# A change to a kernel

A Trainium2 kernel in raw Bass. Each change is traced through the code before it is run; then its result is given, and at the end why.

## The inputs

From the reference program:

~~~python
kernel_name = 'mk_conv_seq_d1_conv_nchw512_b19259'
_drawn_inputs = setup_inputs
def setup_inputs(seed: int = 0):
    np.random.seed(seed)
    _w = jnp.asarray
    def _rec_inputs():
        import jax
        import jax.numpy as jnp
        _gk = jax.random.key(seed)
        x = 7.22e-05 + 1 * jax.random.normal(jax.random.fold_in(_gk, 1), (16, 512, 32, 32), jnp.float32)
        return x
    x = _rec_inputs()
    def _L0_conv_setup():
        import jax, jax.numpy as jnp
        import numpy as np
        C = 512
        NUM_HEADS = 8
        HEAD_DIM = C // NUM_HEADS
        GROUPS = 32
        EPS = 1e-05
        def _group_norm(x, w, b):
            N, Cc, H, W = x.shape
            xg = x.reshape(N, GROUPS, Cc // GROUPS, H, W)
            mean = xg.mean(axis=(2, 3, 4), keepdims=True)
            var = xg.var(axis=(2, 3, 4), keepdims=True)
            xg = (xg - mean) * jax.lax.rsqrt(var + EPS)
            return xg.reshape(N, Cc, H, W) * w[None, :, None, None] + b[None, :, None, None]
        key = jax.random.key(seed)
        ks = jax.random.split(key, 7)
        N, H, W = (16, 32, 32)
        x = jax.random.normal(ks[0], (N, C, H, W), dtype=jnp.float32)
        norm_w = jax.random.normal(ks[1], (C,), dtype=jnp.float32) * 0.02 + 1.0
        norm_b = jax.random.normal(ks[2], (C,), dtype=jnp.float32) * 0.02
        qkv_w = jax.random.normal(ks[3], (3 * C, C), dtype=jnp.float32) * (1.0 / np.sqrt(C))
        qkv_b = jax.random.normal(ks[4], (3 * C,), dtype=jnp.float32) * 0.02
        proj_w = jax.random.normal(ks[5], (C, C), dtype=jnp.float32) * (1.0 / np.sqrt(C))
        proj_b = jax.random.normal(ks[6], (C,), dtype=jnp.float32) * 0.02
        return {'x': x, 'norm_w': norm_w, 'norm_b': norm_b, 'qkv_w': qkv_w, 'qkv_b': qkv_b, 'proj_w': proj_w, 'proj_b': proj_b}
    _L0_conv_all = _L0_conv_setup()
    _L0_conv_in = {k: v for k, v in _L0_conv_all.items() if k in ('norm_w', 'norm_b', 'qkv_w', 'qkv_b', 'proj_w', 'proj_b', )}
    del _L0_conv_all
    return {
        "x": x,
        "L0_conv_norm_w": _L0_conv_in["norm_w"],
        "L0_conv_norm_b": _L0_conv_in["norm_b"],
        "L0_conv_qkv_w": _L0_conv_in["qkv_w"],
        "L0_conv_qkv_b": _L0_conv_in["qkv_b"],
        "L0_conv_proj_w": _L0_conv_in["proj_w"],
        "L0_conv_proj_b": _L0_conv_in["proj_b"],
    }
def setup_inputs(seed=0):
    import zlib
    import numpy as np
    out = dict(_drawn_inputs(seed))
    spreads = {}
    factors = {'L0_conv_norm_w': 8.0,
     'L0_conv_qkv_b': 2.894,
     'L0_conv_proj_b': 21.776,
     'L0_conv_norm_b': 2.891}
    for name, (base, spread) in spreads.items():
        noise = np.random.default_rng([zlib.crc32(name.encode()), seed]).standard_normal(out[name].shape)
        drawn = base * np.exp(spread * noise) if base else spread * noise
        out[name] = jnp.asarray(drawn.astype(out[name].dtype))
    for name, factor in factors.items():
        out[name] = (out[name] * factor).astype(out[name].dtype)
    return out
~~~

## The kernel

This version passes the check below. Parts that the changes do not touch are left out, as marked.

~~~python
from contextlib import ExitStack
import concourse.bass as bass
from concourse import mybir
N_IMG, C, S = 16, 512, 1024
HEADS, D = 8, 64
P128 = 128
KT = C // P128
PAIRS = HEADS // 2
ST = S // P128
TILES = 2 * ST
GRP = 8
GW = 256
HALF = 512
EPS = 1e-5
SCALE = D ** -0.5
CHUNKS = 6
COLUMN = (1, 2, 0)
FIRST = (0, 1, 4, 5, 2, 3)
PIECES = 4
PROJ = 2 * KT
RES = 2
WRING = 2
BLOCKS = 3 * PAIRS + KT
WSTAGE = 8
LAST = N_IMG - 1
QKV_SLOTS = [b + 2 * c for b in (1, 13, 29, 45) for c in range(CHUNKS)]
VT_SLOTS = [b + 7 + 2 * j for b in (1, 13, 29, 45) for j in range(PIECES)]
PROJ_SLOTS = [25, 27, 41, 43, 57, 59, 61, 63]
PROJ_SLOTS_LAST = [25, 27, 41, 43, 45, 47, 49, 51]
STAT_SLOTS = [7, 9, 11, 13]
GN_MEAN_SLOT, GN_VAR_SLOT = 18, 28
NORM_SLOTS = [31, 33, 35, 41]
H_SLOTS = [40, 41, 42, 43]
X_SLOTS = {12: 2, 37: 3}
A_HI_SLOTS = [0, 1, 2, 8]
A_HI_SLOTS_LAST = [53, 55, 57]
PREP_SLOTS = [1, 3, 5, 7, 9, 11, 13, 15]
def found(slots, q):
    return slots.index(q) if q in slots else None
def qkv_at(q, has_next):
    j = found(QKV_SLOTS, q)
    return None if j is None or (j >= 18 and not has_next) else (j // CHUNKS + 1, j % CHUNKS)
def proj_at(q, has_prev, has_next):
    return found(PROJ_SLOTS if has_next else PROJ_SLOTS_LAST, q) if has_prev else None
def a_hi_at(q, has_prev, has_next):
    if has_prev and q in A_HI_SLOTS:
        return A_HI_SLOTS.index(q) - PAIRS
    return None if has_next else found(A_HI_SLOTS_LAST, q)
def vt_at(q, has_next):
    j = found(VT_SLOTS, q)
    return None if j is None or (j >= 12 and not has_next) else (j // PIECES + 1, j % PIECES)
def block_list(has_prev, has_next):
    out = []
    for q in range(PAIRS * TILES):
        if (j := qkv_at(q, has_next)) is not None and j[1] % 2 == 0:
            out.append(("qkv", j[0], j[1] // 2))
        if (c := proj_at(q, has_prev, has_next)) is not None and c % 2 == 0:
            out.append(("proj", c // 2))
    return out
def block_use(n, local):
    if isinstance(n, int) and n == 0:
        return local % WRING, local // WRING + 1
    return local % WRING, n * (BLOCKS // WRING) - KT // WRING + local // WRING + 1
def build(nc, x, wqkvT, bqkv, wpT, bp, gnw, gnb, ident_in, avg_in, out):
    fp32, f32r = mybir.dt.float32, mybir.dt.float32r
    ACT = mybir.ActivationFunctionType
    ALU = mybir.AluOpType
    AX = mybir.AxisListType.X
    w_scr = nc.dram_tensor("w_scr", [3 * PAIRS + KT, P128, 2 * KT * P128], fp32, kind="Internal").ap()
    r_scr = nc.dram_tensor("r_scr", [2, 2, S], fp32, kind="Internal").ap()
    with ExitStack() as ctx:
        def sb(name, shape, dt=fp32):
            return ctx.enter_context(nc.sbuf_tensor(name, shape, dt))
        def sem(name):
            return ctx.enter_context(nc.semaphore(name))
        h_hi = sb("h_hi", [P128, KT, S], f32r)
        h_lo = sb("h_lo", [P128, KT, S], f32r)
        w_ring = sb("w_ring", [P128, WRING, 2, KT, P128], f32r)
        Q = sb("Q", [P128, 2, 2, S], f32r)
        K = sb("K", [P128, 2, 2, 2, S], f32r)
        V = sb("V", [P128, 2, ST, 2, 2 * D], f32r)
        pt_hi = sb("pt_hi", [P128, 2, ST, GW], f32r)
        pt_lo = sb("pt_lo", [P128, 2, ST, GW], f32r)
        prob = sb("prob", [P128, 2, S])
        a_hi = sb("a_hi", [P128, KT, S], f32r)
        a_lo = sb("a_lo", [P128, KT, S], f32r)
        x_t = sb("x_t", [P128, 2, S])
        U = sb("U", [P128, PAIRS, S])
        R = sb("R", [P128, S])
        v32 = sb("v32", [P128, S])
        kq32 = sb("kq32", [P128, 2, HALF])
        o_tmp = sb("o_tmp", [P128, GW])
        res = sb("res", [P128, RES, HALF])
        ident = sb("ident", [P128, P128])
        avg = sb("avg", [P128, P128])
        b_qkv = sb("b_qkv", [P128, 3 * PAIRS])
        b_p = sb("b_p", [P128, KT])
        gn_w = sb("gn_w", [P128, KT])
        gn_b = sb("gn_b", [P128, KT])
        nmax = sb("nmax", [P128, 2])
        rsum = sb("rsum", [P128, 2, TILES])
        rcp = sb("rcp", [P128, TILES])
        rT = sb("rT", [TILES, P128])
        bn6 = sb("bn6", [P128, KT, 2, 6])
        gsum = sb("gsum", [P128, KT])
        gdev4 = sb("gdev4", [P128, KT, 4])
        gmean = sb("gmean", [P128, KT])
        gdev = sb("gdev", [P128, KT])
        gvar = sb("gvar", [P128, KT])
        grs = sb("grs", [P128, KT])
        m_half = sb("m_half", [P128, KT])
        one = sb("one", [P128, 1])
        gn_a = sb("gn_a", [P128, KT])
        gn_c = sb("gn_c", [P128, KT])
        ps_s = ctx.enter_context(nc.psum_tensor("ps_s", [P128, 2, S], fp32))
        ps_t = ctx.enter_context(nc.psum_tensor("ps_t", [P128, S], fp32))
        ps_o = ctx.enter_context(nc.psum_tensor("ps_o", [P128, HALF], fp32))
        ps_f = ctx.enter_context(nc.psum_tensor("ps_f", [P128, HALF], fp32))
        scores_done = sem("scores_done")
        ptrans_done = sem("ptrans_done")
        pv_done = sem("pv_done")
        qkv_done = sem("qkv_done")
        vtrans_done = sem("vtrans_done")
        proj_done = sem("proj_done")
        rtrans_done = sem("rtrans_done")
        gavg_done = sem("gavg_done")
        exp_done = sem("exp_done")
        pt_hi_done = sem("pt_hi_done")
        qkv32_done = sem("qkv32_done")
        v_hi_done = sem("v_hi_done")
        o_copy_done = sem("o_copy_done")
        a_hi_done = sem("a_hi_done")
        h_hi_done = sem("h_hi_done")
        w_hi_done = sem("w_hi_done")
        max_done = sem("max_done")
        pt_lo_done = sem("pt_lo_done")
        v_lo_done = sem("v_lo_done")
        o_add_done = sem("o_add_done")
        rcp_done = sem("rcp_done")
        rcopy_done = sem("rcopy_done")
        stat_done = sem("stat_done")
        gn_read = sem("gn_read")
        gn_done = sem("gn_done")
        h32_done = sem("h32_done")
        res_done = sem("res_done")
        w_lo_done = sem("w_lo_done")
        bias_done = sem("bias_done")
        dve_step = sem("dve_step")
        root_done = sem("root_done")
        kq_hi_done = sem("kq_hi_done")
        split_done = sem("split_done")
        mul_done = sem("mul_done")
        a_lo_done = sem("a_lo_done")
        h_lo_done = sem("h_lo_done")
        half_set = sem("half_set")
        const_in = sem("const_in")
        w_raw_in = [sem(f"w_raw_in{i}") for i in range(WSTAGE)]
        w_stored = [sem(f"w_stored{i}") for i in range(WSTAGE)]
        w_in = [sem(f"w_in{i}") for i in range(WRING)]
        k_copied = sem("k_copied")
        q_moved = [sem(f"q_moved{i}") for i in range(2)]
        x_in = [sem(f"x_in{i}") for i in range(KT)]
        r_out = sem("r_out")
        r_in = sem("r_in")
        res_in = [sem(f"res_in{i}") for i in range(RES)]
        last_w_in = sem("last_w_in")
        last_res_in = [sem(f"last_res_in{i}") for i in range(KT)]
        last_out = sem("last_out")
        res_out = [sem(f"res_out{i}") for i in range(RES)]
        block = ctx.enter_context(nc.Block())
        last_use = BLOCKS * N_IMG - KT - 3
        def over_images(eng, body):
            body(0, False, True)
            with eng.Fori(1, LAST) as n:
                body(n, True, True)
            body(LAST, True, False)
        def w_stage(b):
            return (a_hi, a_lo)[b // KT % 2][:, b % KT, :]
        def ps_t_half(half):
            return ps_t[:, half * HALF:(half + 1) * HALF].rearrange("p (t s) -> p t s", s=P128)
        def pt_half(pt, i, half):
            return pt[:, i // 2 % 2, half * ST // 2:(half + 1) * ST // 2, (i % 2) * P128:(i % 2 + 1) * P128]
        def first_bank(c):
            return ps_s[:, c // 2, c % 2 * HALF:(c % 2 + 1) * HALF] if c < 4 else ps_t[:, (c - 4) * HALF:(c - 3) * HALF]
        def last_bank(c):
            if c < 4:
                return ps_s[:, c // 2, c % 2 * HALF:(c % 2 + 1) * HALF]
            return (ps_t[:, 0:HALF], ps_t[:, HALF:], ps_f[:], ps_o[:])[c - 4]
        def last_res(m):
            return (x_t[:, 0, :], x_t[:, 1, :], v32[:], kq32[:].rearrange("p a s -> p (a s)"))[m]
        def last_w(m, wh, k):
            if m < WRING:
                return w_ring[:, (last_use + m) % WRING, wh, k, :]
            return K[:, 0, m - WRING, wh, k * P128:(k + 1) * P128]
        def w_raw(b):
            place = b if b < 2 else 2 + (b - 2) % 4
            return U[:, place // 2, place % 2 * HALF:(place % 2 + 1) * HALF]
        def w_block(kind):
            return 3 * (kind[1] % PAIRS) + kind[2] if kind[0] == "qkv" else 3 * PAIRS + kind[1]
        def x_home(k):
            return (x_t[:, 0, :], x_t[:, 1, :], U[:, PAIRS - 1, :], R[:])[k]
        def stat_tile(use):
            return (use + 2) % KT
        def x_loads(m, k):
            return 2 * m + 1 if k < 2 else m + 1
        def block_freed(eng, n, kind):
            if kind[0] == "qkv":
                eng.wait_ge(qkv_done, (n * PAIRS + kind[1]) * CHUNKS + 2 * (kind[2] + 1))
            else:
                eng.wait_ge(proj_done, (n - 1) * PROJ + 2 * (kind[1] + 1))
        @block.sync
        def _(sp):
            def load_stat(m, use):
                k = stat_tile(use)
                src = x.rearrange("n c s -> (n c) s")[bass.ds(m * C + k * P128, P128), :]
                if use < 2:
                    sp.wait_ge(h_lo_done, KT * m - KT + use + 1)
                else:
                    sp.wait_ge(stat_done, KT * m + use - 1)
                sp.dma_start(x_t[:, use % 2, :], src).then_inc(x_in[use % 2], 16)
            def load_x(m, k):
                sp.dma_start(x_home(k), x[m, k * P128:(k + 1) * P128, :]).then_inc(x_in[k], 16)
            def load_raw(b):
                if b >= 6:
                    sp.wait_ge(w_lo_done, b - 3)
                if b < 3 * PAIRS:
                    col = COLUMN[b % 3] * C + b // 3 * P128
                    src = wqkvT[:, col:col + P128]
                else:
                    m = b - 3 * PAIRS
                    src = wpT[:, m * P128:(m + 1) * P128]
                sp.dma_start(w_raw(b).rearrange("p (k o) -> p k o", k=KT),
                             src.rearrange("(k p) o -> p k o", p=P128)).then_inc(w_raw_in[b % WSTAGE], 16)
            def store_w(b):
                sp.wait_ge(w_hi_done, b + 1)
                sp.wait_ge(w_lo_done, b + 1)
                sp.dma_start(w_scr[b], w_stage(b).bitcast(fp32)).then_inc(w_stored[b % WSTAGE], 16)
            def load_w(b, slot):
                sp.dma_start(w_ring[:, slot].rearrange("p a k o -> p (a k o)").bitcast(fp32), w_scr[b]).then_inc(w_in[slot], 16)
            def copy_k(P, par, half):
                sp.wait_ge(split_done, P * 4 + 1 + half)
                cols = slice(half * HALF, (half + 1) * HALF)
                sp.dma_start(K[D:P128, par, 0, :, cols].bitcast(fp32), K[0:D, par, 0, :, cols].bitcast(fp32)).then_inc(k_copied, 16)
                sp.dma_start(K[0:D, par, 1, :, cols].bitcast(fp32), K[D:P128, par, 1, :, cols].bitcast(fp32)).then_inc(k_copied, 16)
            def move_q(P, par, half):
                sp.wait_ge(split_done, P * 4 + 3 + half)
                cols = slice(half * HALF, (half + 1) * HALF)
                sp.dma_start(Q[D:P128, par, 0, cols].bitcast(fp32), kq32[0:D, half, :]).then_inc(q_moved[half], 16)
                sp.dma_start(Q[0:D, par, 1, cols].bitcast(fp32), kq32[D:P128, half, :]).then_inc(q_moved[half], 16)
            def spread_r(P, par):
                sp.wait_ge(rcopy_done, P + 1)
                sp.dma_start(r_scr[par].rearrange("h (t s) -> (h t) s", s=P128), rT[:]).then_inc(r_out, 16)
                sp.wait_ge(r_out, (P + 1) * 16)
                sp.dma_start(R[0:D, :], r_scr[par, 0:1, :].broadcast_to((D, S))).then_inc(r_in, 16)
                sp.dma_start(R[D:P128, :], r_scr[par, 1:2, :].broadcast_to((D, S))).then_inc(r_in, 16)
            def res_use(m, c):
                return c % RES, m * (PROJ // RES) + c // RES + 1
            def load_res(m, c):
                s, uses = res_use(m, c)
                if c >= RES:
                    sp.wait_ge(res_out[s], (uses - 1) * 16)
                mt, half = c // 2, c % 2
                sp.dma_start(res[:, s, :], x[m, mt * P128:(mt + 1) * P128, half * HALF:(half + 1) * HALF]
                             ).then_inc(res_in[s], 16)
            def store_res(m, c):
                s, _ = res_use(m, c)
                mt, half = c // 2, c % 2
                sp.wait_ge(res_done, m * PROJ + c + 1)
                sp.dma_start(out[m, mt * P128:(mt + 1) * P128, half * HALF:(half + 1) * HALF], res[:, s, :]
                             ).then_inc(res_out[s], 16)
            for k in range(KT):
                load_x(0, k)
            sp.dma_start(ident[:], ident_in).then_inc(const_in, 16)
            sp.dma_start(avg[:], avg_in).then_inc(const_in, 16)
            sp.dma_start(b_qkv[:], bqkv).then_inc(const_in, 16)
            sp.dma_start(b_p[:], bp).then_inc(const_in, 16)
            sp.dma_start(gn_w[:], gnw).then_inc(const_in, 16)
            sp.dma_start(gn_b[:], gnb).then_inc(const_in, 16)
            for b in range(6):
                load_raw(b)
            for b in range(WSTAGE):
                store_w(b)
                if b + 6 < WSTAGE:
                    load_raw(b + 6)
            for t in range(WRING):
                b = w_block(("qkv", 1, t))
                sp.wait_ge(w_stored[b], 16)
                load_w(b, t)
            for half in range(2):
                copy_k(0, 0, half)
            for half in range(2):
                move_q(0, 0, half)
            def body(n, has_prev, has_next):
                blocks = block_list(has_prev, has_next)
                following = ([("qkv", 1, 0), ("qkv", 1, 1)] if has_next else [("proj", 0), ("proj", 1)])
                blocks_from = blocks + following
                def load_after(local):
                    block_freed(sp, n, blocks[local])
                    nxt = local + WRING
                    if nxt < len(blocks):
                        slot = block_use(n, nxt)[0]
                    elif has_next:
                        slot = block_use(n + 1, nxt - len(blocks))[0]
                    else:
                        slot = (last_use + nxt - len(blocks)) % WRING
                    b = w_block(blocks_from[nxt])
                    if not has_prev:
                        sp.wait_ge(w_stored[b % WSTAGE], 16 * (b // WSTAGE + 1))
                    load_w(b, slot)
                for q in range(PAIRS * TILES):
                    p, i = q // TILES, q % TILES
                    P = n * PAIRS + p
                    if not has_prev and (k := found(PREP_SLOTS, q)) is not None:
                        load_raw(WSTAGE + k)
                    if not has_prev and (k := found(PREP_SLOTS, q - 2)) is not None:
                        store_w(WSTAGE + k)
                    if i == 2 and (p > 0 or has_prev):
                        spread_r(P - 1, (p - 1) % 2)
                    if (j := qkv_at(q - 1, has_next)) is not None and j[1] % 2 == 1:
                        load_after(blocks.index(("qkv", j[0], j[1] // 2)))
                    if (c := proj_at(q - 1, has_prev, has_next)) is not None and c % 2 == 1:
                        load_after(blocks.index(("proj", c // 2)))
                    if (j := qkv_at(q - 2, has_next)) is not None:
                        if j[1] < 2:
                            copy_k(n * PAIRS + j[0], j[0] % 2, j[1])
                        elif j[1] >= 4:
                            move_q(n * PAIRS + j[0], j[0] % 2, j[1] - 4)
                    if (c := proj_at(q - 2, has_prev, has_next)) is not None:
                        store_res(n - 1, c)
                    if (c := proj_at(q + 1, has_prev, has_next)) is not None:
                        load_res(n - 1, c)
                    if has_next:
                        if (k := found(STAT_SLOTS, q + 1)) is not None:
                            load_stat(n + 1, k)
                        if q in X_SLOTS:
                            if X_SLOTS[q] == 3:
                                sp.wait_ge(mul_done, n * PAIRS + 2)
                            elif has_prev:
                                sp.wait_ge(a_lo_done, n * PAIRS)
                            else:
                                sp.wait_ge(h_lo_done, KT)
                            load_x(n + 1, X_SLOTS[q])
                if has_prev and has_next:
                    store_res(n - 1, PROJ - 1)
                    results = n * (16 * PROJ // RES)
                    for s in range(RES):
                        sp.wait_ge(res_out[s], results)
                    load_after(blocks.index(("proj", KT - 1)))
            over_images(sp, body)
            sp.wait_ge(scores_done, (PAIRS * N_IMG - 1) * TILES)
            for m in range(WRING, KT):
                w = w_scr[3 * PAIRS + m].rearrange("p (a s) -> p a s", a=2)
                sp.dma_start(K[:, 0, m - WRING, :, 0:HALF].bitcast(fp32), w).then_inc(last_w_in, 16)
            sp.wait_ge(h_lo_done, KT * N_IMG)
            sp.wait_ge(v_lo_done, PAIRS * N_IMG * PIECES)
            sp.wait_ge(q_moved[0], PAIRS * N_IMG * 32)
            sp.wait_ge(q_moved[1], PAIRS * N_IMG * 32)
            for m in range(KT):
                sp.dma_start(last_res(m), x[LAST, m * P128:(m + 1) * P128, :]).then_inc(last_res_in[m], 16)
            spread_r(PAIRS * N_IMG - 1, 1)
            sp.wait_ge(res_out[0], LAST * (16 * PROJ // RES))
            sp.wait_ge(res_out[1], LAST * (16 * PROJ // RES))
            for c in range(PROJ):
                m, half = c // 2, c % 2
                cols = slice(half * HALF, (half + 1) * HALF)
                sp.wait_ge(res_done, LAST * PROJ + c + 1)
                sp.dma_start(out[LAST, m * P128:(m + 1) * P128, cols], last_res(m)[:, cols]).then_inc(last_out, 16)
            sp.wait_ge(last_out, 16 * PROJ)
        @block.tensor
        def _(pe):
            o_free = [None]
            fill_free = [None]
            def take_fill_bank(freed_by):
                if fill_free[0] is not None:
                    pe.wait_ge(*fill_free[0])
                fill_free[0] = freed_by
            def in_ring(w):
                return lambda wh, k: w_ring[:, w, wh, k, :]
            def in_stage(b):
                return lambda wh, k: w_stage(b)[:, wh * HALF + k * P128:wh * HALF + (k + 1) * P128]
            def three_passes(w, hi, lo, cols, bank=ps_f[:]):
                steps = [(k, wh, mov) for k in range(KT) for wh, mov in ((0, hi), (0, lo), (1, hi))]
                for j, (k, wh, mov) in enumerate(steps):
                    last = nc.tensor.matmul(bank, w(wh, k), mov[:, k, cols], start=(j == 0), stop=(j == len(steps) - 1))
                return last
            def first_chunk(j):
                b, half = FIRST[j] // 2, FIRST[j] % 2
                pe.wait_ge(w_hi_done, b + 1)
                pe.wait_ge(w_lo_done, b + 1)
                three_passes(in_stage(b), h_hi, h_lo, slice(half * HALF, (half + 1) * HALF), first_bank(j)
                             ).then_inc(qkv_done, 1)
            def qkv_chunk(P, c, ring, loads):
                if c % 2 == 0:
                    pe.wait_ge(w_in[ring], loads * 16)
                half = c % 2
                take_fill_bank((qkv32_done, P * CHUNKS + c + 1))
                three_passes(in_ring(ring), h_hi, h_lo, slice(half * HALF, (half + 1) * HALF)).then_inc(qkv_done, 1)
            def h_ready(m):
                pe.wait_ge(h_hi_done, (m + 1) * KT)
                pe.wait_ge(h_lo_done, (m + 1) * KT)
            def proj_chunk(m, c, ring, loads):
                if c == 0:
                    pe.wait_ge(a_hi_done, (m + 1) * PAIRS)
                    pe.wait_ge(a_lo_done, (m + 1) * PAIRS)
                if c % 2 == 0:
                    pe.wait_ge(w_in[ring], loads * 16)
                half = c % 2
                take_fill_bank((res_done, m * PROJ + c + 1))
                three_passes(in_ring(ring), a_hi, a_lo, slice(half * HALF, (half + 1) * HALF)).then_inc(proj_done, 1)
            def group_average(m, step):
                pe.wait_ge(gn_done, 2 * m + 1 + step)
                o_free[0] = (gn_read, 2 * m + 1 + step)
                nc.tensor.matmul(ps_o[:, GW:GW + KT], avg[:], gsum[:], start=True, stop=True).then_inc(gavg_done, 1)
            def transpose_v(P, piece):
                pe.wait_ge(qkv32_done, P * CHUNKS + 3 + piece // 2)
                o_free[0] = (v_lo_done, P * PIECES + piece + 1)
                for j in range(2):
                    t = 2 * piece + j
                    last = nc.tensor.transpose(ps_o[:, GW + j * P128:GW + (j + 1) * P128], v32[:, t * P128:(t + 1) * P128], ident[:])
                last.then_inc(vtrans_done, 1)
            def transpose_p(P, i):
                for half in range(2):
                    if i > 0 or not (isinstance(P, int) and P == 0):
                        pe.wait_ge(pt_lo_done, 2 * (P * TILES + i) - 1 + half)
                    for t in range(half * ST // 2, (half + 1) * ST // 2):
                        cols = slice(t * P128, (t + 1) * P128)
                        last = nc.tensor.transpose(ps_t[:, cols], prob[:, i % 2, cols], ident[:])
                    last.then_inc(ptrans_done, 1)
            def scores(P, par, i):
                if i == 0:
                    pe.wait_ge(k_copied, (P + 1) * 64)
                    pe.wait_ge(q_moved[0], (P + 1) * 32)
                if i == ST // 2:
                    pe.wait_ge(q_moved[1], (P + 1) * 32)
                hd, t = i // ST, i % ST
                for half in range(2):
                    for hl in range(2):
                        last = nc.tensor.matmul(ps_s[:, i % 2, half * HALF:(half + 1) * HALF],
                                                Q[:, par, hd, t * P128:(t + 1) * P128],
                                                K[:, par, hd, hl, half * HALF:(half + 1) * HALF],
                                                start=(hl == 0), stop=(hl == 1))
                last.then_inc(scores_done, 1)
            def pv_group(P, par, g):
                pe.wait_ge(pt_lo_done, 2 * (P * TILES + 2 * g + 2))
                if g == 0:
                    pe.wait_ge(v_lo_done, (P + 1) * PIECES)
                if o_free[0] is not None:
                    pe.wait_ge(*o_free[0])
                    o_free[0] = None
                if g > 0 or not (isinstance(P, int) and P == 0):
                    pe.wait_ge(o_add_done, P * GRP + g)
                for t in range(ST):
                    for j, pt in enumerate((pt_hi, pt_lo)):
                        last = nc.tensor.matmul(ps_o[:, 0:GW], V[:, par, t, g // 4, :], pt[:, g % 2, t, :],
                                                start=(t == 0 and j == 0), stop=(t == ST - 1 and j == 1))
                last.then_inc(pv_done, 1)
            def transpose_r(P):
                pe.wait_ge(rcp_done, P + 1)
                o_free[0] = (rcopy_done, P + 1)
                nc.tensor.transpose(ps_o[0:TILES, GW:GW + P128], rcp[:], ident[:]).then_inc(rtrans_done, 1)
            pe.wait_ge(const_in, 96)
            group_average(0, 0)
            pe.wait_ge(gn_read, 1)
            group_average(0, 1)
            pe.wait_ge(gn_read, 2)
            h_ready(0)
            for j in range(CHUNKS):
                first_chunk(j)
            pe.wait_ge(qkv32_done, CHUNKS)
            transpose_v(0, 0)
            scores(0, 0, 0)
            pe.wait_ge(v_lo_done, 1)
            transpose_v(0, 1)
            scores(0, 0, 1)
            for piece in (2, 3):
                pe.wait_ge(v_lo_done, piece)
                transpose_v(0, piece)
            def body(n, has_prev, has_next):
                fill_free[0] = None
                o_free[0] = (v_lo_done, (n * PAIRS + 1) * PIECES)
                blocks = block_list(has_prev, has_next)
                for q in range(PAIRS * TILES):
                    p, i = q // TILES, q % TILES
                    P = n * PAIRS + p
                    pe.wait_ge(exp_done, P * TILES + i + 1)
                    if i + 2 < TILES:
                        scores(P, p % 2, i + 2)
                    elif p < PAIRS - 1 or has_next:
                        scores(P + 1, (p + 1) % 2, i + 2 - TILES)
                    transpose_p(P, i)
                    if i == 0 and (p > 0 or has_prev):
                        pv_group(P - 1, (p - 1) % 2, GRP - 1)
                        transpose_r(P - 1)
                    if i > 0 and i % 2 == 0:
                        pv_group(P, p % 2, i // 2 - 1)
                    if has_next and q in (GN_MEAN_SLOT, GN_VAR_SLOT):
                        group_average(n + 1, (GN_MEAN_SLOT, GN_VAR_SLOT).index(q))
                    if (j := vt_at(q, has_next)) is not None:
                        transpose_v(n * PAIRS + j[0], j[1])
                    if (j := qkv_at(q, has_next)) is not None:
                        if j == (PAIRS, 0):
                            h_ready(n + 1)
                        qkv_chunk(n * PAIRS + j[0], j[1], *block_use(n, blocks.index(("qkv", j[0], j[1] // 2))))
                    if (c := proj_at(q, has_prev, has_next)) is not None:
                        proj_chunk(n - 1, c, *block_use(n, blocks.index(("proj", c // 2))))
            over_images(pe, body)
            last_pair = PAIRS * N_IMG - 1
            pv_group(last_pair, (PAIRS - 1) % 2, GRP - 1)
            transpose_r(last_pair)
            def last_projection(c, k):
                cols = slice(c % 2 * HALF, (c % 2 + 1) * HALF)
                for wh, mov in ((0, a_hi), (0, a_lo), (1, a_hi)):
                    last = nc.tensor.matmul(last_bank(c), last_w(c // 2, wh, k), mov[:, k, cols],
                                            start=(k == 0 and wh == 0 and mov is a_hi), stop=(k == KT - 1 and wh == 1))
                return last
            pe.wait_ge(a_hi_done, last_pair)
            pe.wait_ge(a_lo_done, last_pair)
            pe.wait_ge(res_done, LAST * PROJ)
            pe.wait_ge(w_in[last_use % WRING], (last_use // WRING + 1) * 16)
            pe.wait_ge(w_in[(last_use + 1) % WRING], ((last_use + 1) // WRING + 1) * 16)
            pe.wait_ge(last_w_in, 32)
            for c in range(PROJ):
                if c == PROJ - 1:
                    pe.wait_ge(o_add_done, PAIRS * N_IMG * GRP)
                    pe.wait_ge(rcopy_done, PAIRS * N_IMG)
                for k in range(KT - 1):
                    last_projection(c, k)
            pe.wait_ge(a_hi_done, last_pair + 1)
            pe.wait_ge(a_lo_done, last_pair + 1)
            for c in range(PROJ):
                last_projection(c, KT - 1).then_inc(proj_done, 1)
        @block.scalar
        def _(act):
            def exp_tile(P, par, i):
                act.wait_ge(max_done, P * TILES + i + 1)
                if i == 0 and not (isinstance(P, int) and P < 2):
                    act.wait_ge(rcp_done, P - 1)
                nc.scalar.activation(prob[:, i % 2, :], ps_s[:, i % 2, :], ACT.Exp, bias=nmax[:, i % 2:i % 2 + 1],
                                     accum_out=rsum[:, par, i:i + 1]).then_inc(exp_done, 1)
            def pt_hi_tile(P, i):
                g = i // 2
                for half in range(2):
                    act.wait_ge(ptrans_done, 2 * (P * TILES + i) + 1 + half)
                    if half == 0 and i % 2 == 0 and (g >= 2 or not (isinstance(P, int) and P == 0)):
                        act.wait_ge(pv_done, P * GRP + g - 1)
                    nc.scalar.copy(pt_half(pt_hi, i, half), ps_t_half(half)).then_inc(pt_hi_done, 1)
            def qkv32(P, p, c, bank=ps_f[:], count=None):
                t, half = c // 2, c % 2
                cols = slice(half * HALF, (half + 1) * HALF)
                b = 3 * p + COLUMN[t]
                act.wait_ge(qkv_done, P * CHUNKS + c + 1 if count is None else count)
                if t == 0 and not (isinstance(P, int) and P == 0):
                    act.wait_ge(q_moved[half], P * 32)
                if t == 2:
                    act.wait_ge(split_done, P * 4 + 1 + half)
                nc.scalar.activation(v32[:, cols] if t == 1 else kq32[:, half, :], bank, ACT.Identity,
                                     bias=b_qkv[:, b:b + 1]).then_inc(qkv32_done, 1)
            def v_hi(P, par, piece):
                act.wait_ge(vtrans_done, P * PIECES + piece + 1)
                dst = V[:, par, 2 * piece:2 * piece + 2].rearrange("p t h c -> p (t h) c")[:, :, 0:D]
                nc.scalar.copy(dst, ps_o[:, GW:2 * GW].rearrange("p (a c) -> p a c", c=D)).then_inc(v_hi_done, 1)
            def o_copy(P, g):
                act.wait_ge(pv_done, P * GRP + g + 1)
                if g // 4 == 0:
                    nc.scalar.copy(o_tmp[0:D, :], ps_o[D:P128, 0:GW]).then_inc(o_copy_done, 1)
                else:
                    nc.scalar.copy(o_tmp[D:P128, :], ps_o[0:D, 0:GW]).then_inc(o_copy_done, 1)
            def a_hi_pair(P, p):
                act.wait_ge(mul_done, P + 1)
                nc.scalar.copy(a_hi[:, p, :], U[:, p, :]).then_inc(a_hi_done, 1)
            def h_hi_tile(m, k):
                act.wait_ge(h32_done, m * KT + k + 1)
                if k == 0 and not (isinstance(m, int) and m == 0):
                    act.wait_ge(qkv_done, m * PAIRS * CHUNKS)
                nc.scalar.copy(h_hi[:, k, :], x_home(k)).then_inc(h_hi_done, 1)
            def w_hi(b):
                act.wait_ge(w_raw_in[b % WSTAGE], 16 * (b // WSTAGE + 1))
                if b >= WSTAGE:
                    act.wait_ge(w_stored[b % WSTAGE], 16 * (b // WSTAGE))
                if WSTAGE <= b < WSTAGE + 3:
                    act.wait_ge(qkv_done, CHUNKS)
                is_q = b < 3 * PAIRS and b % 3 == 2
                nc.scalar.mul(w_stage(b)[:, 0:HALF], w_raw(b), SCALE if is_q else 1.0
                              ).then_inc(w_hi_done, 1)
            for b in range(3):
                w_hi(b)
# ... lines 587 to 590 left out
            act.wait_ge(bias_done, 1)
            for j in range(CHUNKS):
                qkv32(0, 0, FIRST[j], first_bank(j), j + 1)
            v_hi(0, 0, 0)
            v_hi(0, 0, 1)
# ... lines 596 to 598 left out
            def body(n, has_prev, has_next):
                for q in range(PAIRS * TILES):
                    p, i = q // TILES, q % TILES
                    P = n * PAIRS + p
# ... lines 603 to 635 left out
        def _(dve):
            def as32(ap):
                return ap.bitcast(fp32)
            def max_tile(P, i):
                dve.wait_ge(scores_done, P * TILES + i + 1)
                nc.vector.tensor_reduce(nmax[:, i % 2:i % 2 + 1], ps_s[:, i % 2, :], AX, ALU.max,
                                        negate=True).then_inc(max_done, 1)
            def pt_lo_tile(P, i):
                for half in range(2):
                    dve.wait_ge(pt_hi_done, 2 * (P * TILES + i) + 1 + half)
                    nc.vector.tensor_tensor(pt_half(pt_lo, i, half), ps_t_half(half), as32(pt_half(pt_hi, i, half)),
                                            ALU.subtract).then_inc(pt_lo_done, 1)
            def v_lo(P, par, piece):
                dve.wait_ge(v_hi_done, P * PIECES + piece + 1)
                both = V[:, par, 2 * piece:2 * piece + 2].rearrange("p t h c -> p (t h) c")
                nc.vector.tensor_tensor(both[:, :, D:2 * D], ps_o[:, GW:2 * GW].rearrange("p (a c) -> p a c", c=D),
                                        as32(both[:, :, 0:D]), ALU.subtract).then_inc(v_lo_done, 1)
            def o_add(P, p, g):
                dve.wait_ge(o_copy_done, P * GRP + g + 1)
                if g == 0 and not (isinstance(P, int) and P < PAIRS):
                    dve.wait_ge(a_lo_done, P - PAIRS + 1)
                own = slice(0, D) if g // 4 == 0 else slice(D, P128)
                nc.vector.tensor_tensor(U[own, p, (g % 4) * GW:(g % 4 + 1) * GW], ps_o[own, 0:GW], o_tmp[own, :],
                                        ALU.add).then_inc(o_add_done, 1)
            def recip(P, par):
                dve.wait_ge(exp_done, (P + 1) * TILES)
                if not (isinstance(P, int) and P == 0):
                    dve.wait_ge(rtrans_done, P)
                nc.vector.reciprocal(rcp[:], rsum[:, par, :]).then_inc(rcp_done, 1)
            def r_copy(P):
                dve.wait_ge(rtrans_done, P + 1)
                if not (isinstance(P, int) and P == 0):
                    dve.wait_ge(r_out, P * 16)
                    dve.wait_ge(mul_done, P)
                nc.vector.tensor_copy(rT[:], ps_o[0:TILES, GW:GW + P128]).then_inc(rcopy_done, 1)
            steps = [0]
            def link(ins, m, per=24):
                steps[0] += 1
                ins.then_inc(dve_step, 1)
                dve.wait_ge(dve_step, m * per + steps[0])
            GN_LINKS = 3 + 7
            def stats_tile(k, src):
                for half in range(2):
                    ins = nc.vector.bn_stats(bn6[:, k, half, :], src[:, half * HALF:(half + 1) * HALF])
                ins.then_inc(stat_done, 1)
            parts = bn6[:].rearrange("p k h (e f) -> p (k h e) f", f=3)
            means = parts[:, :, 1].rearrange("p (k e) -> p k e", e=4)
            def channel_means(m):
                dve.wait_ge(stat_done, (m + 1) * KT)
                nc.vector.tensor_reduce(gsum[:], means, AX, ALU.add).then_inc(gn_done, 1)
            def deviations(m):
                dve.wait_ge(gavg_done, 2 * m + 1)
                steps[0] = 0
                nc.vector.tensor_scalar(gmean[:], ps_o[:, GW:GW + KT], 0.25, None, ALU.mult).then_inc(gn_read, 1)
                dve.wait_ge(gn_read, 2 * m + 1)
                every = gmean[:].rearrange("p (k o) -> p k o", o=1).broadcast_to((P128, KT, 4))
                link(nc.vector.tensor_tensor(gdev4[:], means, every, ALU.subtract), m, GN_LINKS)
                flat = gdev4[:].rearrange("p k e -> p (k e)")
                link(nc.vector.tensor_tensor(flat, flat, flat, ALU.mult), m, GN_LINKS)
                link(nc.vector.scalar_tensor_tensor(out=flat, in0=parts[:, :, 2], scalar=4.0 / S, in1=flat,
                                                    op0=ALU.mult, op1=ALU.add), m, GN_LINKS)
                nc.vector.tensor_reduce(gsum[:], gdev4[:], AX, ALU.add).then_inc(gn_done, 1)
            def group_variance(m):
                dve.wait_ge(gavg_done, 2 * m + 2)
                nc.vector.tensor_scalar(gvar[:], ps_o[:, GW:GW + KT], 0.25, EPS, ALU.mult, ALU.add).then_inc(gn_read, 1)
            def coefficients(m):
                dve.wait_ge(root_done, m + 1)
                link(nc.vector.tensor_tensor(gvar[:], gvar[:], grs[:], ALU.mult), m, GN_LINKS)
                link(nc.vector.tensor_tensor(gvar[:], gvar[:], grs[:], ALU.mult), m, GN_LINKS)
                link(nc.vector.tensor_scalar(gvar[:], gvar[:], -0.5, 1.5, ALU.mult, ALU.add), m, GN_LINKS)
                link(nc.vector.tensor_tensor(gvar[:], grs[:], gvar[:], ALU.mult), m, GN_LINKS)
                link(nc.vector.tensor_tensor(gn_a[:], gvar[:], gn_w[:], ALU.mult), m, GN_LINKS)
                link(nc.vector.tensor_tensor(gdev[:], gmean[:], gn_a[:], ALU.mult), m, GN_LINKS)
                link(nc.vector.tensor_tensor(gn_c[:], gn_b[:], gdev[:], ALU.subtract), m, GN_LINKS)
            def h32_tile(m, k):
                dve.wait_ge(x_in[k], 16 * x_loads(m, k))
                nc.vector.tensor_scalar(x_home(k), x_home(k), gn_a[:, k:k + 1], gn_c[:, k:k + 1],
                                        ALU.mult, ALU.add).then_inc(h32_done, 1)
            def proj_out(m, c):
                dve.wait_ge(proj_done, m * PROJ + c + 1)
                dve.wait_ge(res_in[c % RES], 16 * (m * (PROJ // RES) + c // RES + 1))
                nc.vector.scalar_tensor_tensor(out=res[:, c % RES, :], in0=ps_f[:], scalar=b_p[:, c // 2:c // 2 + 1],
                                               in1=res[:, c % RES, :], op0=ALU.add, op1=ALU.add).then_inc(res_done, 1)
            def w_lo(b):
                dve.wait_ge(w_hi_done, b + 1)
                hi, lo = w_stage(b)[:, 0:HALF], w_stage(b)[:, HALF:]
                is_q = b < 3 * PAIRS and b % 3 == 2
                nc.vector.scalar_tensor_tensor(out=lo, in0=w_raw(b), scalar=SCALE if is_q else 1.0, in1=as32(hi),
                                               op0=ALU.mult, op1=ALU.subtract).then_inc(w_lo_done, 1)
            def h_lo_first(k):
                dve.wait_ge(h_hi_done, k + 1)
                nc.vector.tensor_tensor(h_lo[:, k, :], x_home(k), as32(h_hi[:, k, :]), ALU.subtract).then_inc(h_lo_done, 1)
            for k in range(KT):
                dve.wait_ge(x_in[k], 16)
# ... lines 730 to 747 left out
            for half in range(2):
                dve.wait_ge(qkv32_done, half + 1)
                cols = slice(half * HALF, (half + 1) * HALF)
                rows = (slice(0, D), slice(D, P128))
                for hd in range(2):
                    last = nc.vector.tensor_copy(K[rows[hd], 0, hd, 0, cols], kq32[rows[hd], half, :])
                last.then_inc(kq_hi_done, 1)
                dve.wait_ge(kq_hi_done, half + 1)
                for hd in range(2):
                    last = nc.vector.tensor_tensor(K[rows[hd], 0, hd, 1, cols], kq32[rows[hd], half, :],
                                                   as32(K[rows[hd], 0, hd, 0, cols]), ALU.subtract)
                last.then_inc(split_done, 1)
            v_lo(0, 0, 0)
# ... lines 761 to 765 left out
            def body(n, has_prev, has_next):
                for q in range(PAIRS * TILES):
                    p, i = q // TILES, q % TILES
                    P = n * PAIRS + p
# ... lines 770 to 816 left out
            for c in range(PROJ):
                m, cols = c // 2, slice(c % 2 * HALF, (c % 2 + 1) * HALF)
                dve.wait_ge(proj_done, LAST * PROJ + c + 1)
                dve.wait_ge(last_res_in[m], 16)
# ... lines 821 to 823 left out
        def _(pool):
            def h_lo_tile(m, k):
                pool.wait_ge(h_hi_done, m * KT + k + 1)
                nc.gpsimd.tensor_tensor(h_lo[:, k, :], x_home(k), h_hi[:, k, :].bitcast(fp32),
                                        ALU.subtract).then_inc(h_lo_done, 1)
                pool.wait_ge(h_lo_done, m * KT + k + 1)
            def split_kq(P, par, c, computed=None):
                t, half = c // 2, c % 2
                cols = slice(half * HALF, (half + 1) * HALF)
                pool.wait_ge(qkv32_done, P * CHUNKS + c + 1 if computed is None else computed)
                rows = (slice(0, D), slice(D, P128))
                hi = [Q[rows[hd], par, hd, cols] if t == 2 else K[rows[hd], par, hd, 0, cols] for hd in range(2)]
                count = P * 4 + (c if c < 2 else c - 2) + 1
                for hd in range(2):
                    ins = nc.gpsimd.tensor_tensor(hi[hd], kq32[rows[hd], half, :], one[rows[hd], :].broadcast_to((D, HALF)),
                                                  ALU.mult)
                ins.then_inc(kq_hi_done, 1)
                pool.wait_ge(kq_hi_done, count)
                for hd in range(2):
                    lo = kq32[rows[hd], half, :] if t == 2 else K[rows[hd], par, hd, 1, cols]
                    ins = nc.gpsimd.tensor_tensor(lo, kq32[rows[hd], half, :], hi[hd].bitcast(fp32), ALU.subtract)
                ins.then_inc(split_done, 1)
                pool.wait_ge(split_done, count)
            def divide_pair(P, p):
                pool.wait_ge(r_in, (P + 1) * 32)
                pool.wait_ge(o_add_done, (P + 1) * GRP)
                nc.gpsimd.tensor_tensor(U[:, p, :], U[:, p, :], R[:], ALU.mult).then_inc(mul_done, 1)
                pool.wait_ge(mul_done, P + 1)
            def a_lo_pair(P, p):
                pool.wait_ge(a_hi_done, P + 1)
                nc.gpsimd.tensor_tensor(a_lo[:, p, :], U[:, p, :], a_hi[:, p, :].bitcast(fp32),
                                        ALU.subtract).then_inc(a_lo_done, 1)
                pool.wait_ge(a_lo_done, P + 1)
            def root(m):
                pool.wait_ge(gn_read, 2 * m + 2)
                nc.gpsimd.tensor_tensor(grs[:], gvar[:], m_half[:], ALU.pow).then_inc(root_done, 1)
                pool.wait_ge(root_done, m + 1)
# ... lines 861 to 865 left out
            for c in (4, 5):
                split_kq(0, 0, c, FIRST.index(c) + 1)
            def body(n, has_prev, has_next):
                for q in range(PAIRS * TILES):
                    p, i = q // TILES, q % TILES
                    P = n * PAIRS + p
# ... lines 872 to 884 left out
def kernel(x, L0_conv_norm_w, L0_conv_norm_b, L0_conv_qkv_w, L0_conv_qkv_b, L0_conv_proj_w, L0_conv_proj_b):
# ... lines 886 to 888 left out
    x, nw, nb, qw, qb, pw, pb = (np.asarray(a) for a in (
        x, L0_conv_norm_w, L0_conv_norm_b, L0_conv_qkv_w, L0_conv_qkv_b, L0_conv_proj_w, L0_conv_proj_b))
    group = C // 32
    arrays = {
        "x": np.ascontiguousarray(x.reshape(N_IMG, C, S)),
# ... lines 894 to 899 left out
        "ident_in": np.eye(P128, dtype=np.float32),
        "avg_in": np.kron(np.eye(P128 // group, dtype=np.float32), np.full((group, group), 1.0 / group, np.float32)),
    }
    nc = bacc.Bacc("TRN2", target_bir_lowering=False, num_devices=1, dynamic_dma_scratch_size=1024)
    aps = [nc.dram_tensor(n, a.shape, mybir.dt.from_np(a.dtype), kind="ExternalInput").ap() for n, a in arrays.items()]
    out = nc.dram_tensor("out", (N_IMG, C, S), mybir.dt.float32, kind="ExternalOutput").ap()
# ... lines 906 to 909 left out
~~~

## The check

Each version is built for the chip and then run in the instruction-level simulator with its race detector on. The run must end, and the outputs must be finite and agree with the reference within bounds. A version can fail by a data race, a semaphore race, a deadlock, NaN or inf, wrong values, a read of memory that it has not written, or a refusal by the build. The simulator fills memory that was never written with NaN and refuses most reads of bytes that still belong to an earlier tile.

## Change 1, to the kernel above

~~~diff
--- before.py
+++ after.py
@@ -383,12 +383,28 @@
                 for j, (k, wh, mov) in enumerate(steps):
                     last = nc.tensor.matmul(bank, w(wh, k), mov[:, k, cols], start=(j == 0), stop=(j == len(steps) - 1))
                 return last
-            def first_chunk(j):
-                b, half = FIRST[j] // 2, FIRST[j] % 2
-                pe.wait_ge(w_hi_done, b + 1)
-                pe.wait_ge(w_lo_done, b + 1)
-                three_passes(in_stage(b), h_hi, h_lo, slice(half * HALF, (half + 1) * HALF), first_bank(j)
-                             ).then_inc(qkv_done, 1)
+            def first_chunks(group):
+                for j in group:
+                    pe.wait_ge(w_hi_done, FIRST[j] // 2 + 1)
+                    pe.wait_ge(w_lo_done, FIRST[j] // 2 + 1)
+                passes = [(k, wh, mov) for k in range(KT) for wh, mov in ((0, h_hi), (0, h_lo), (1, h_hi))]
+                n = len(group)
+                def half_pass(j, step, row, start, stop):
+                    b, half = FIRST[j] // 2, FIRST[j] % 2
+                    k, wh, mov = passes[step]
+                    rows = slice(row * D, (row + 1) * D)
+                    return nc.tensor.matmul(first_bank(j), in_stage(b)(wh, k)[rows], mov[rows, k, half * HALF:(half + 1) * HALF],
+                                            start=start, stop=stop)
+                for tau in range(n * len(passes)):
+                    upper, lower = -tau % n, (1 - tau) % n
+                    step = tau // n
+                    final = step == len(passes) - 1
+                    first = half_pass(group[upper], step, 0, tau < 2, final and upper == 1)
+                    second = half_pass(group[lower], step, 1, tau == 0, final and lower != 1)
+                    if final and upper == 1:
+                        first.then_inc(qkv_done, 1)
+                    if final and lower != 1:
+                        second.then_inc(qkv_done, 1)
             def qkv_chunk(P, c, ring, loads):
                 if c % 2 == 0:
                     pe.wait_ge(w_in[ring], loads * 16)
@@ -464,8 +480,8 @@
             group_average(0, 1)
             pe.wait_ge(gn_read, 2)
             h_ready(0)
-            for j in range(CHUNKS):
-                first_chunk(j)
+            first_chunks((0, 1, 2))
+            first_chunks((3, 4, 5))
             pe.wait_ge(qkv32_done, CHUNKS)
             transpose_v(0, 0)
             scores(0, 0, 0)
~~~

### Trace

1. Diff hunks.
 - Hunk 1 replaces `first_chunk(j)` by `first_chunks(group)`. It touches the waits on `w_hi_done` and `w_lo_done`, the matmul operands (now 64-partition slices of `w_stage(b)`, `h_hi` and `h_lo`), the six banks of `first_bank`, the start and stop flags, and the increments of `qkv_done`.
 - Hunk 2 replaces the loop over six chunks by `first_chunks((0, 1, 2))` and `first_chunks((3, 4, 5))`.

2. Does every chunk receive every product? `upper, lower = -tau % n, (1 - tau) % n` with n=3, `step = tau // n`, and 4*3=12 passes, so tau runs 0..35.
 - tau=0: upper 0, lower 1, step 0.
 - tau=1: upper 2, lower 0, step 0.
 - tau=2: upper 1, lower 2, step 0.
 - tau=18, 19, 20 (step 6): (0,1), (2,0), (1,2) again.
 - tau=33, 34, 35 (step 11): (0,1), (2,0), (1,2).
 Within each step each index appears once as upper (rows 0:64) and once as lower (rows 64:128). The two halves make up the 128-row contraction, and `passes` lists the same (k, wh, mov) triples as `three_passes`. Nothing is lost or doubled. Only the fp32 addition order changes, which is rounding-sized.

3. Start flags. The first touch of index 0 is the upper at tau=0, where `tau < 2` gives start. Index 1 is first touched by the lower at tau=0, where `tau == 0` gives start. Index 2 is first touched by the upper at tau=1, again a start. At tau=1 the lower (index 0) has no start, and at tau=2 neither has. So each bank gets exactly one start, on its earliest matmul.
 Could one chunk's start clear another's written bits? The zero region is one 2 KiB bank by the written quadrants. `first_bank` gives `ps_s[:, 0, 0:512]`, `ps_s[:, 0, 512:]`, `ps_s[:, 1, 0:512]`, `ps_s[:, 1, 512:]` and the two halves of `ps_t`: six outputs of 512 fp32, one bank each. Open groups never share a bank, so the suspicion closes.

4. Stop flags and increments. The last touches are: index 0, lower at tau=34; index 1, upper at tau=35; index 2, lower at tau=35. The expressions `final and upper == 1` and `final and lower != 1` hit tau=34 lower (0), tau=35 upper (1) and tau=35 lower (2). At tau=33 upper is 0 and lower is 1, so neither fires. The tau=34 upper (2) does not fire.
 `qkv_done` thus goes 1, 2, 3 in the order 0, 1, 2, and the second group takes it to 4, 5, 6. The consumer is `qkv32(0, 0, FIRST[j], first_bank(j), j + 1)`, so chunk j needs count j+1. That matches, and the total of six still equals `CHUNKS` for every later formula.

5. Does count 1 really mean that chunk 0 is whole? Its upper half was last written at tau=33, by another row group than the signalling tau=34 lower. The TensorE page states that matmuls, even concurrent row-tiled ones, start and complete in program order, so the signal covers the earlier half. The tau=35 pair likewise signals in issue order, first index 1, then index 2. A later ACT read of bank 0 meets only PE writes to other banks. No semaphore race appears.

6. Two row tiles in one bank. Rows 0:64 and 64:128 occupy different row groups and may run concurrently, and the Trainium skill warns that TensorE writes from different row tiles into one bank at the same time raise a collision. Issue order is U0(bank 0), L0(bank 1), U1(bank 2), L1(bank 0), U2(bank 1), L2(bank 2), U3(bank 0), L3(bank 1).
 - Each neighbouring issue pair goes to different banks: U0/L0 use 0 and 1, L0/U1 use 1 and 2, U1/L1 use 2 and 0, L1/U2 use 0 and 1.
 - The nearest reuse is U_t then L_{t+1}, for example U0 then L1 on bank 0. L1 needs the lower row group, which L0 holds. L0 starts no earlier than U0 and also streams 512 columns. So L1 cannot begin streaming before U0 has streamed.
 - L_t then U_{t+2}, for example L0 then U2 on bank 1, has U1 occupying the upper row group in between.
 The three-chunk rotation keeps simultaneous matmuls on different banks. No semaphore separates these accesses, so a detector demanding one for any two row tiles would object. What closes the collision is queue order plus row-group occupancy; that is the thinnest point in the change.

7. Group boundary. tau=35 of the first group writes indices 1 and 2, that is banks 1 and 2. The next group's tau=0 writes chunks 3 and 4, so no bank is shared. The matmuls that follow wait on `pe.wait_ge(qkv32_done, CHUNKS)` before `transpose_v` and `scores`, so `ps_s` and `ps_t` are not overwritten before ACT has read them. Before the first group, `group_average` uses `ps_o`, a separate bank.

8. Operand legality. `in_stage(b)(wh, k)[rows]` is [64, 128] f32r and `mov[rows, k, ...]` is [64, 512] f32r. Both start at partition 0 or both at 64, which the tile-position rule allows. The output is [128, 512] from partition 0, one bank. Widths and dtypes are as in the full version. The Trainium skill states no ban on float32r with 64-row tiles; that remains a small uncertainty about the build.

9. Earlier waits. `FIRST` maps group 0 to weights b = 0, 0, 2, so both waits reach 3 before the first matmul; formerly chunk 0 needed only 1. Can this hang? ACT runs `for b in range(3): w_hi(b)` at the head of its stream, needing only raw loads 0 to 2, and SP issues those before any store. The DVE lines that call `w_lo` are partly left out. The printed DVE wait on first-projection output, `dve.wait_ge(qkv32_done, half + 1)`, comes after that gap, and no printed line makes `w_lo(2)` depend on `qkv_done`. Group 1 needs b = 2, 1, 1, already covered. Having both waits at 3 also covers b=0, because counts are cumulative.

10. Reuse of the staging buffers. `w_hi(8..10)` waits `qkv_done >= CHUNKS`. Count 6 comes from the very last matmul, so every read of stages 0 to 2 is finished by ordered completion. `h_hi` and `h_lo` are complete by `h_ready(0)`, before either group. On the ACT side chunk 2 is `FIRST[2]=4`, and its `split_done` wait depends on chunk 0's drain, which count 1 releases. No cycle forms.

11. Weighing. Sums, start flags, stop flags and counts all agree. The riskiest new access is the second row tile's write into a bank the first row tile has just written. It is closed by `upper, lower = -tau % n, (1 - tau) % n` with in-order matmuls. The remaining doubts are a stricter detector for row tiles and a builder rule on half-height f32r operands. The forecast is a pass.

Verdict before the run: it passes the check (chance of passing: 75 in 100).

### Result

The version failed with a data race.

~~~text
PsumBankConflict: PSUM bank conflict (core 0): PE WRITE(ps_s) and the earlier PE WRITE(ps_s) both use PSUM bank 0, partitions 0-31, and nothing orders them: the earlier instruction is PE instruction #3 and engine PE is only synchronized with PE instructions through #2. PSUM collision: two Tensor Engine matmuls from different row tiles (stationary operands at SBUF partitions 0 and 64, tiling mode 64x128) write the same PSUM bank quadrant (partitions 0-127 and 0-127) without ordering. The PE array runs different row tiles of one tiling mode concurrently; on trn2 this is NRT error 1004 (PSUM_COLLISION) at 4 or more fp32 columns per matmul and silently wrong sums at 1-2 columns.
Prior Instruction I-782 :  PE Matmult wait:S[w_lo_done]>=3 out=[dt.float32@ps_s_set:[[2048, 128], [1, 512]]] in=[dt.float32r@h_hi_set:[[4096, 64], [1, 512]], dt.float32r@a_hi_set:[[4096, 64], [1, 128]]] start_tensor_calc=True stop_tensor_calc=False tile_size=(64, 128) tile_position=(0, 0) 
Current Instruction I-785 :  PE Matmult out=[dt.float32@ps_s_set:[[2048, 128], [1, 512]]] in=[dt.float32r@h_hi_set+262144:[[4096, 64], [1, 512]], dt.float32r@a_hi_set+262144:[[4096, 64], [1, 128]]] start_tensor_calc=False stop_tensor_calc=False tile_size=(64, 128) tile_position=(64, 0) 
~~~

## Trying a fix

Step 6 found this hazard but accepted queue order as its cure. The message names its first pair: I-782, the upper half of chunk 0, and I-785, the lower half at `tau` 1, both on bank 0. The repair is to add a completion wait before each bank handover.

~~~diff
--- before.py
+++ after.py
@@ -125,4 +125,5 @@
         rtrans_done = sem("rtrans_done")
         gavg_done = sem("gavg_done")
+        tile_done = sem("tile_done")
         exp_done = sem("exp_done")
         pt_hi_done = sem("pt_hi_done")
~~~

placeholder Chance of passing: 1 in 100.

The patched version failed with a data race.

~~~text
PsumBankConflict: PSUM bank conflict (core 0): PE WRITE(ps_s) and the earlier PE WRITE(ps_s) both use PSUM bank 0, partitions 0-31, and nothing orders them: the earlier instruction is PE instruction #3 and engine PE is only synchronized with PE instructions through #2. PSUM collision: two Tensor Engine matmuls from different row tiles (stationary operands at SBUF partitions 0 and 64, tiling mode 64x128) write the same PSUM bank quadrant (partitions 0-127 and 0-127) without ordering. The PE array runs different row tiles of one tiling mode concurrently; on trn2 this is NRT error 1004 (PSUM_COLLISION) at 4 or more fp32 columns per matmul and silently wrong sums at 1-2 columns. Order the two with a semaphore wait, or put them on different banks. (neuron-cc's scheduler fences such pairs, in a pass concourse does not run; Tile serializes the accesses to each PSUM bank.)
[cut]
~~~

### A second try, on top of the first

The first try named the right cause, but its patch fell short: it only declared `tile_done`, with no increment and no wait, and its forecast was left unwritten. The same conflict therefore remains. PE instruction #3 is the upper matmul of `tau` 0 on bank 0. The lower matmul of `tau` 1 writes that bank from partition 64, while PE is synchronized only through #2. The line `upper, lower = -tau % n, (1 - tau) % n` sets this off: lower `tau` follows upper `tau - 1`, and upper `tau` follows lower `tau - 2`. Each is three matmuls back in issue order. The repair counts matmuls on `row_done` and waits for that third one. Of a group's 72 matmuls, 69 raise it; the last three raise `qkv_done`.

~~~diff
--- before.py
+++ after.py
@@ -155,4 +155,5 @@
         h_lo_done = sem("h_lo_done")
         half_set = sem("half_set")
+        row_done = sem("row_done")
         const_in = sem("const_in")
         w_raw_in = [sem(f"w_raw_in{i}") for i in range(WSTAGE)]
@@ -391,4 +392,5 @@
                 passes = [(k, wh, mov) for k in range(KT) for wh, mov in ((0, h_hi), (0, h_lo), (1, h_hi))]
                 n = len(group)
+                base = group[0] // n * (2 * n * len(passes) - n)
                 def half_pass(j, step, row, start, stop):
                     b, half = FIRST[j] // 2, FIRST[j] % 2
@@ -401,10 +403,12 @@
                     step = tau // n
                     final = step == len(passes) - 1
+                    if tau > 1:
+                        pe.wait_ge(row_done, base + 2 * tau - 2)
                     first = half_pass(group[upper], step, 0, tau < 2, final and upper == 1)
+                    first.then_inc(qkv_done if final and upper == 1 else row_done, 1)
+                    if tau > 0:
+                        pe.wait_ge(row_done, base + 2 * tau - 1)
                     second = half_pass(group[lower], step, 1, tau == 0, final and lower != 1)
-                    if final and upper == 1:
-                        first.then_inc(qkv_done, 1)
-                    if final and lower != 1:
-                        second.then_inc(qkv_done, 1)
+                    second.then_inc(qkv_done if final and lower != 1 else row_done, 1)
             def qkv_chunk(P, c, ring, loads):
                 if c % 2 == 0:
~~~

Every handover of a bank between row tiles now waits for the matmul that last wrote it, while two neighbouring matmuls on other banks may still overlap. The highest wait in a group is `base + 69`, which its first 69 matmuls reach, so no wait hangs; `base` is 0, then 69. The order of `qkv_done` is unchanged. The remaining risk is a second fault that the conflict hid, such as how the simulator sees accumulation across row tiles; a pass is likely. Chance of passing: 86 in 100.

The patched version passed the check.

The last run confirms that the patched version passes; it was not run on a chip. The patch cures the fault: each wait covers the bank's last writer, and the two matmuls issued in between may still be in flight. The three-chunk rotation stays; what goes is only streaming into a bank before its other row tile has finished. `tile_done` from the first try remains unused and could be removed.

## Why change 1 failed

The rule is on the PSUM page: different row tiles may not write one bank at the same time, and software must synchronize them. Rotation only puts other banks between the two writes. Before the change, each matmul had 128-row operands in one row tile, for which queue order sufficed.

On a chip (not run) simultaneous writes give error 1004 or silently wrong sums; no run here shows whether this rotation makes them coincide.

The trace in hindsight. Step 6 found the exact pair, "U0 then L1 on bank 0", and noted that "a detector demanding one for any two row tiles would object". It still closed the hazard by "queue order plus row-group occupancy".

Occupancy was assumed to order PSUM writes. "L1 cannot begin streaming before U0 has streamed" concerns input streaming, and the TensorE page says that one matmul's drain overlaps the next one's fill. The loop over `tau` prints no `wait_ge`, which showed the fault before the run.

Step 11 repeated the error by naming `upper, lower = -tau % n, (1 - tau) % n` as the closing line; that is an issue pattern, not a wait. The patched version keeps that line and adds the waits.

Step 5's in-order completion makes a count on `qkv_done` or `row_done` meaningful, but without a wait it does not supply this ordering. The flag, count and bank arithmetic of steps 2 to 4 recounts correctly.

To carry over. When matmuls from different row tiles of one tiling mode write the same quadrants of one PSUM bank, look for a completion wait or an explicit drain at each handover from one row tile to the other, or give the row tiles different banks. Rotating banks in issue order is not such a wait.
